# A change to a kernel

A Trainium2 kernel in raw Bass. Each change is traced through the code before it is run; then its result is given, and at the end why.

## The inputs

The reference program's inputs, by name, type and shape:

~~~text
x: float32 [8, 256, 256]
ctx_1024: float32 [8, 120, 256]
L0_ffn_w1_w: float32 [1024, 256]
L0_ffn_w1_s: float32 [1024]
L0_ffn_w2_w: float32 [1024, 256]
L0_ffn_w2_s: float32 [1024]
L0_ffn_h1_w: float32 [1024, 1024]
L0_ffn_h1_s: float32 [1024]
L0_ffn_h2_w: float32 [1024, 1024]
L0_ffn_h2_s: float32 [1024]
L0_ffn_w3_w: float32 [256, 1024]
L0_ffn_w3_s: float32 [256]
~~~

## The kernel

This version passes the check below. Parts that the changes do not touch are left out, as marked.

~~~python
import concourse.bass as bass
from concourse import mybir
from contextlib import ExitStack
NB = 8
TB = 256
D = 256
S = 120
F = 1024
NT = 4
TT = 512
NC = 2
EPS = 1e-5
# ... lines 13 to 19 left out
RING = 8
# ... lines 21 to 28 left out
def xattn_ffn(nc, x, ctx_tok, ctx_feat, w12, h1, h2, w3, cols, s3, out):
# ... lines 30 to 34 left out
    with ctx:
        def sb(name, shape, dt, where=ctx):
            return where.enter_context(nc.sbuf_tensor(name, shape, dt))
        def sem(name):
            return ctx.enter_context(nc.semaphore(name))
# ... lines 40 to 51 left out
        early = ExitStack()
        with early:
            gw = {n: sb(f"g_{n}", sh, f32, early) for n, sh in
                  (("w1", [128, 2, F]), ("w2", [128, 2, F]), ("h1", [128, 4, 4, 512]), ("h2", [128, 4, 4, 512]),
                   ("w3", [128, 8, D]))}
            gx = sb("gx", [128, 2, D], f32, early)
            gct = sb("gct", [S, D], f32, early)
            gcf = sb("gcf", [128, 2, S], f32, early)
            gst = sb("gst", [128, 2, 6], f32, early)
            gmv = sb("gmv", [128, 2, 2], f32, early)
            grs = sb("grs", [128, 2], f32, early)
            gxn = sb("gxn", [128, 2, D], f32, early)
            gxt = sb("gxt", [128, 2, TB], f32, early)
            ggl = sb("ggl", [S, TB], f32, early)
            ghh = sb("ghh", [S, TB], f32, early)
            gX = sb("gX", [128, 2, TB], f32, early)
            gSL = sb("gSL", [128, TB], f32, early)
# ... lines 69 to 74 stand in the diff
        TL = sb("TL", [128, RING, TT], f32r)
        WR = [sb(f"WR{i}", [128, 4 * 512], f32r) for i in range(WRING)]
        WB = [sb(f"WB{i}", [128, 4 * 512], bf16) for i in range(WRING)]
        W12 = sb("W12", [128, 2, 2, 2, 512], f32r)
        X = sb("X", [128, 2, 2, 2, TT], f32r)
        SLY = sb("SLY", [128, 4, TT], f32)
        SL, Y = SLY[:, 0:2, :], SLY[:, 2:4, :]
        ct = sb("ct", [128, 2, 2, D], f32)
        cf = sb("cf", [128, 2, 2, 2, S], f32)
        xn = [sb(f"xn{i}", [128, 2, 2, D], f32) for i in range(2)]
        xt = sb("xt", [128, 2, 2, TB], f32)
        gl = sb("gl", [S, 2, TB], f32)
        hh = sb("hh", [S, 2, TB], f32)
        st = sb("st", [128, 2, 4, 2, 9], f32)
        mv = sb("mv", [128, 2, 4, 2, 2], f32)
        rs = sb("rs", [128, 2, 4, 2], f32)
        wS = {n: nc.dram_tensor(f"blocks_{n}", [len(STORED), 128, 4, 512], bf16, kind="Internal").ap() for n in ("h1", "h2")}
        P = [ctx.enter_context(nc.psum_tensor(f"P{i}", [128, 512], f32)) for i in range(8)]
        s_x0 = [sem("s_in0a"), sem("s_in0b")]
        s_x = [sem(f"s_in{b}") for b in range(NB)]
# ... lines 95 to 98 left out
        s_w12 = [sem(f"s_w12{i}") for i in range(2)]
# ... lines 100 to 107 left out
        s_nm, s_keep = sem("s_nm"), [sem("s_keep0"), sem("s_keep1")]
# ... lines 109 to 113 left out
        s_tr = [sem("s_tr1"), sem("s_tr2")]
        s_xt, s_gl, s_X0 = sem("s_xt"), sem("s_gl"), sem("s_X0")
        s_s, s_o = sem("s_s"), sem("s_o")
        e_mv, e_rs, e_xn, e_tr, e_xt, e_s = (sem(f"e_{n}") for n in ("mv", "rs", "xn", "tr", "xt", "s"))
        e_gl, e_h, e_o, e_X0 = (sem(f"e_{n}") for n in ("gl", "h", "o", "X0"))
        s_h, s_x2, s_X1 = sem("s_h"), sem("s_x2"), sem("s_X1")
        s_mm1, s_sl, s_g = sem("s_mm1"), sem("s_sl"), sem("s_g")
        s_td, s_hi, s_lo, s_tf, s_pre = sem("s_td"), sem("s_hi"), sem("s_lo"), sem("s_tf"), sem("s_pre")
        s_p, s_sn, s_cd, s_ge = sem("s_p"), sem("s_sn"), sem("s_cd"), sem("s_ge")
        s_m4, s_y, s_y2, s_out = sem("s_m4"), sem("s_y"), sem("s_y2"), sem("s_out")
        s_ab, s_fl, s_fp, s_ft = sem("s_ab"), sem("s_fl"), sem("s_fp"), sem("s_ft")
        g_w, g_in, g_out = sem("g_w"), sem("g_in"), sem("g_out")
        g_st, g_mv, g_ve, g_rs, g_xn, g_tr = (sem(f"g_{n}") for n in ("st", "mv", "ve", "rs", "xn", "tr"))
        g_xt, g_s, g_gl, g_h, g_o, g_x2 = (sem(f"g_{n}") for n in ("xt", "s", "gl", "h", "o", "x2"))
        g_m, g_sl, g_A, g_B, g_C, g_m3, g_y, g_y2 = (sem(f"g_{n}") for n in ("m", "sl", "A", "B", "C", "m3", "y", "y2"))
        x_v = x.rearrange("(b p j) d -> b p j d", j=2, p=128)
        out_v = out.rearrange("(b p j) d -> b p j d", j=2, p=128)
        def side(b):
            return P[2 + b % 2]
        def piece(j):
            return P[(2, 5)[j]]
        def carried(j):
            return P[(1, 4)[j]][:, 0:D]
        def half_done(eng, j, early, n, late):
            if j == 0:
                eng.wait_ge(early, n)
            else:
                eng.wait_ge(late, 1)
        def gate_no(t, m, p=1):
            return 8 * p + m if t == 0 else 8 + 8 * t + m
        def bank1(t, i, p=1):
            return P[(TURN0 if (t, p) == (0, 0) else TURN[t % 2])[i % 6]]
        def tokens1(t, p):
            return slice(p * TB, (p + 1) * TB) if t == 0 else slice(0, TT)
        LOWER_FIRST = {(0, 2), (0, 4)} | {(1, p) for p in (0, 2, 4, 6)}
        def nth(L, s):
            return ORDER[L].index(s)
# ... lines 151 to 160 left out
        def bank(c, L, s, m):
            if L == 0 and s in (0, 5):
                return P[FIRST[m]]
            return P[SETS[(s + L) % 2][m]]
# ... lines 165 to 171 left out
        def consumed(eng, t, i, p=1):
# ... lines 173 to 199 left out
        SUMS = {1: ((0, 1), (0, 0), (0, 0), 0), 2: ((1, 1), (0, 0), (0, 0), 4), 6: ((1, 0), (0, 0), (0, 0), 8),
# ... lines 201 to 219 left out
        def tested(i):
# ... lines 221 to 228 left out
            return (xn[0], xt)[n][:, :, :, :].rearrange("p a b d -> p (a b d)")
        def reuse_upper(eng, r):
            c, L = max(at for at, n in ENTRIES.items() if n <= r)
# ... lines 232 to 235 left out
        def reuse(eng, r):
            c, L = max(at for at, n in ENTRIES.items() if n <= r)
# ... lines 238 to 243 left out
        def _(eng):
            def load_x(b):
                eng.dma_start(xs[:, 2 * b:2 * b + 2, :], x_v[b]).then_inc(s_x[b], 16)
            def load_cf(t):
                if t >= 2:
                    eng.wait_ge(s_s, 2 * (t - 1))
                eng.dma_start(cf[:, t % 2, :, :, :], ctx_feat[:, t, :, :, :]).then_inc(s_cf[t], 16)
# ... lines 251 to 259 left out
            def load_check(i):
# ... lines 261 to 272 left out
                else:
                    k, blks = divmod((i - 6) % 8, 2)
# ... lines 275 to 278 left out
            eng.dma_start(cf[:, 0, 0, :, :], ctx_feat[:, 0, 0, :, :]).then_inc(e_cf, 16)
            load_x(1)
            eng.dma_start(ct[:, 0, 0, :], ctx_tok[:, 0, :]).then_inc(e_ct, 16)
            eng.dma_start(cf[:, 0, 1, :, :], ctx_feat[:, 0, 1, :, :]).then_inc(s_cf[0], 16)
            eng.dma_start(ct[:, 0, 1, :], ctx_tok[:, 1, :]).then_inc(s_ct[0], 16)
            eng.dma_start(sc[:, :], cols).then_inc(s_sc, 16)
            eng.wait_ge(s_w12[0], 16)
            load_x(2)
            load_x(3)
            eng.wait_ge(s_w12[1], 16)
# ... lines 289 to 319 left out
            with eng.If(v != 0):
                eng.wait_ge(s_out, 16 * (NB + 2))
# ... lines 322 to 326 left out
                for b in range(NB):
# ... lines 328 to 331 left out
                    eng.dma_start(gct[:, :], ctx_tok[0:S, b, :]).then_inc(g_in, 16)
                    eng.wait_ge(g_y2, b + 1)
                    eng.dma_start(out_v[b], gx[:, :, :]).then_inc(g_out, 16)
                eng.wait_ge(g_out, 16 * NB)
            eng.wait_ge(s_out, 16 * (NB + 2))
        @block.gpsimd
        def _(eng):
# ... lines 339 to 352 left out
            def load_w12(i):
                eng.dma_start(W12[:, i, :, :, :], w12[:, i, :, :, :]).then_inc(s_w12[i], 16)
# ... lines 355 to 381 left out
                if r >= WRING:
                    reuse_upper(eng, r - WRING)
                for p in range(4):
                    if PAIRS[p][0] == L:
                        eng.wait_ge(s_S[p], 16)
                eng.dma_start(upper_place(r), wS[("h1", "h2")[L]][STORED[s]].rearrange("p k o -> p (k o)")).then_inc(s_wb[r % WRING], 16)
                if r >= WRING:
                    reuse(eng, r - WRING)
                eng.dma_start(place(r), wS[("h1", "h2")[L]][STORED[s]].rearrange("p k o -> p (k o)")).then_inc(s_w[r % WRING], 16)
            rstd_half(0, 0)
            rstd_half(0, 1)
            load_w12(0)
            rstd(0, 1)
            eng.wait_ge(s_rs[0], 2)
            eng.wait_ge(s_nm, 1)
# ... lines 397 to 405 stand in the diff
            load_upper_block(MADE, h1, BLOCK[5])
            load_block(0, h1, BLOCK[0])
            load_raw(0)
            rstd(0, 3)
            load_raw(1)
            load_raw(2)
            load_raw(3)
            rstd(1, 2)
            rstd(1, 3)
            for p in range(1, 5):
                load_sum(0, 0, p)
            load_w(0, 0, 6)
            load_w(0, 1, 0)
            for p in range(1, 5):
                load_sum(0, 1, p)
# ... lines 421 to 446 left out
            with eng.If(v != 0):
                for b in range(NB):
# ... lines 449 to 453 left out
                        eng.tensor_tensor(grs[:, :], grs[:, :], mhalf[:, :], ALU.pow).then_inc(g_rs, 1)
        @block.scalar
        def _(eng):
            def magnitude(i):
                eng.wait_ge(s_chk[i % 4], 16 * (i // 4 + 1))
                eng.activation(tested(i), tested(i), ACT.Abs).then_inc(s_ab, 1)
            def table(func):
                eng.activation(spare[:, :], mhalf[:, :], func)
            def copy_t(b):
                eng.wait_ge(s_tr[0], b + 1)
                if b >= 2:
                    eng.wait_ge(s_s, b - 1)
                eng.activation(xt[:, b % 2, :, :], side(b)[:, :].rearrange("p (c t) -> p c t", c=2),
                               ACT.Copy).then_inc(s_xt, 1)
            def act_s(b):
                eng.wait_ge(s_s, b + 1)
                if b >= 2:
                    eng.wait_ge(s_h, b - 1)
                eng.activation(gl[:, b % 2, :], side(b)[0:S, 0:TB], ACT.Gelu_apprx_tanh).then_inc(s_gl, 1)
            def first(b):
                t = b // 2
                eng.wait_ge(s_tr[1], b + 1)
                if t >= 2 and b % 2 == 0:
                    eng.wait_ge(s_mm1, 16 * t)
                eng.activation(X[:, t % 2, 0, :, (b % 2) * TB:(b % 2 + 1) * TB],
                               side(b)[:, :].rearrange("p (c t) -> p c t", c=2), ACT.Copy).then_inc(s_X0, 1)
            def copy_half(j):
                half_done(eng, j, e_tr, 1, s_tr[0])
                eng.activation(xt[:, 0, :, j * 128:(j + 1) * 128], piece(j)[:, 0:TB].rearrange("p (c t) -> p c t", c=2),
                               ACT.Copy).then_inc(e_xt if j == 0 else s_xt, 1)
            def act_half(j):
                half_done(eng, j, e_s, 1, s_s)
                eng.activation(gl[:, 0, j * 128:(j + 1) * 128], piece(j)[0:S, 0:128],
                               ACT.Gelu_apprx_tanh).then_inc(e_gl if j == 0 else s_gl, 1)
# ... lines 488 to 493 stand in the diff
                               ACT.Copy).then_inc(s_X0, 1)
            def silu(t, m, p=1):
                g = gate_no(t, m, p)
                eng.wait_ge(s_mm1, 2 * g + 1)
                if g >= 2:
                    eng.wait_ge(s_g, g - 1)
                if (t, m) == (2, 0):
                    eng.wait_ge(s_fl, 9)
                at = tokens1(t, p)
                eng.activation(SL[:, g % 2, at], bank1(t, 2 * m, p)[:, at], ACT.Silu, scale=sc[:, m:m + 1]).then_inc(s_sl, 1)
            def hi(c, L, s, kk):
                f = fill(c, L, s, kk)
                if s in PLAIN:
                    source_ready(eng, c, L, 4 * PLAIN[s][0] + kk, PLAIN[s][1])
                else:
# ... lines 509 to 512 left out
                eng.activation(TH[:, f % RING, :], operand(c, L, s, kk), ACT.Copy).then_inc(s_hi, 1)
            def hi4(c, half, k):
# ... lines 515 to 518 left out
                eng.activation(TH[:, f % RING, :], target(c, 1)[:, k, half, :], ACT.Copy, scale=SMALL).then_inc(s_hi, 1)
            def make_rounded(half):
                eng.wait_ge(s_wb[MADE], 16)
                at = slice(half * 1024, (half + 1) * 1024)
                eng.activation(WR[MADE][:, at], WB[MADE][:, at], ACT.Copy).then_inc(s_conv, 1)
            def snap(c, L, s, m):
# ... lines 525 to 528 left out
                eng.activation(tile(target(c, L), to, m), bank(c, L, s, m)[:, :], ACT.Copy).then_inc(s_sn, 1)
            def put_back(c, m):
                consumed_last(eng, 2 * c + 1, SETS[0][m])
                eng.activation(bank(c, 0, 2, m)[:, :], tile(target(c, 0), (1, 0), m), ACT.Copy).then_inc(s_pre, 1)
# ... lines 533 to 610 left out
            def layer1(t):
                for m in range(8 if t == 0 else 0):
# ... lines 613 to 615 left out
                    if m == 6:
                        copy_t(2)
                for m in range(8):
                    silu(t, m)
                    if t == 0 and m == 5:
                        copy_t(3)
                    if t == 2 and m in (3, 4):
                        copy_t(3 + m)
                    if t % 2 == 0 and m % 2 == 1:
                        hi(t // 2, 0, 0, m // 2)
                    if t % 2 == 1 and 3 <= m <= 6:
                        hi(t // 2, 0, 1, m - 3)
                    if (t, m) in BESIDE1:
                        magnitude(BESIDE1[t, m])
            table(ACT.Gelu_apprx_tanh)
            copy_half(0)
# ... lines 632 to 641 stand in the diff
            layer1(0)
            early_products(0)
            layer1(1)
            late_products(0)
            for c in range(NC):
                square(c)
                gelu(c, 1, (1, 0), 0)
                gelu(c, 1, (1, 0), 1)
                for i in range(4):
                    hi4(c, 1, 4 + i)
                    if i >= 2:
                        if c == 0:
                            copy_t(2 + i)
                        else:
                            gelu(c, 1, (1, 0), i)
                if c == 0:
                    gelu(0, 1, (1, 0), 2)
                    gelu(0, 1, (1, 0), 3)
                    act_s(4)
                    act_s(5)
                for k in range(8):
                    hi4(c, 0, k)
                if c == 0:
                    first(4)
                    first(5)
                    layer1(2)
                    early_products(1)
                    layer1(3)
                    late_products(1)
# ... lines 671 to 677 stand in the diff
                    eng.activation(ggl[:, :], P[1][0:S, 0:TB], ACT.Gelu_apprx_tanh).then_inc(g_gl, 1)
                    eng.wait_ge(g_tr, 2 * b + 2)
                    eng.activation(gX[:, :, :], P[0][:, :].rearrange("p (c t) -> p c t", c=2), ACT.Copy).then_inc(g_xt, 1)
                    for m in range(8):
                        eng.wait_ge(g_m, 24 * b + m + 1)
                        eng.activation(gSL[:, :], P[3][:, 0:TB], ACT.Silu, scale=sc[:, m:m + 1]).then_inc(g_sl, 1)
                    for n, (dst, done) in enumerate(((gB, g_B), (gA, g_C))):
                        for m in range(8):
                            eng.wait_ge(g_m, 24 * b + 8 + 8 * n + m + 1)
                            col = 16 + 8 * n + m
                            eng.activation(dst[:, m, :], P[3][:, 0:TB], ACT.Gelu, scale=sc[:, col:col + 1]).then_inc(done, 1)
        @block.vector
        def _(eng):
            def stats(norm, b):
                spread(norm, b)
                gather(norm, b)
# ... lines 694 to 703 left out
            def scale(norm, b):
                if b >= 2:
                    eng.wait_ge(s_tr[norm], b - 1)
                eng.wait_ge(s_mv[norm], b + 1)
                eng.wait_ge(s_rs[norm], b + 1)
                for j in range(2):
                    eng.tensor_scalar(xn[norm][:, b % 2, j, :], xs[:, 2 * b + j, :], mv[:, norm, b % 4, j, 0:1],
                                      rs[:, norm, b % 4, j:j + 1], ALU.subtract, ALU.mult).then_inc(s_xn[norm], 1)
# ... lines 712 to 722 left out
            def scale_half(norm, j):
                half_done(eng, j, e_mv, norm + 1, s_mv[norm])
                half_done(eng, j, e_rs, norm + 1, s_rs[norm])
                eng.tensor_scalar(xn[norm][:, 0, j, :], carried(j) if norm else xs[:, j, :], mv[:, norm, 0, j, 0:1], rs[:, norm, 0, j:j + 1],
                                  ALU.subtract, ALU.mult).then_inc(s_xn[norm], 1)
            def gate_half(j):
                half_done(eng, j, e_gl, 1, s_gl)
                at = slice(j * 128, (j + 1) * 128)
                eng.tensor_tensor(hh[:, 0, at], piece(j)[0:S, 0:128], gl[:, 0, at],
                                  ALU.mult).then_inc(e_h if j == 0 else s_h, 1)
            def first_half_0():
                eng.wait_ge(e_tr, 2)
                eng.tensor_copy(X[:, 0, 0, :, 0:128], piece(0)[:, 0:TB].rearrange("p (c t) -> p c t", c=2)).then_inc(e_X0, 1)
            def second_half(j):
                half_done(eng, j, e_X0, 1, s_X0)
                at = slice(j * 128, (j + 1) * 128)
                last = eng.tensor_tensor(X[:, 0, 1, :, at], piece(j)[:, 0:TB].rearrange("p (c t) -> p c t", c=2),
                                         X[:, 0, 0, :, at].bitcast(f32), ALU.subtract)
                if j == 1:
                    last.then_inc(s_X1, 1)
            def gate(b):
                eng.wait_ge(s_gl, b + 1)
                if b >= 2:
                    eng.wait_ge(s_o, b - 1)
                eng.tensor_tensor(hh[:, b % 2, :], side(b)[0:S, 0:TB], gl[:, b % 2, :], ALU.mult).then_inc(s_h, 1)
            def resid(b):
                add_in(b)
                stats(1, b)
            def add_in(b):
                eng.wait_ge(s_o, b + 1)
                r = xs[:, 2 * b:2 * b + 2, :]
                eng.tensor_tensor(r, side(b)[:, :].rearrange("p (j d) -> p j d", j=2), r, ALU.add).then_inc(s_x2, 1)
                eng.wait_ge(s_x2, b)
            def second(b):
                t = b // 2
                eng.wait_ge(s_X0, b + 1)
                at = slice((b % 2) * TB, (b % 2 + 1) * TB)
                eng.tensor_tensor(X[:, t % 2, 1, :, at], side(b)[:, :].rearrange("p (c t) -> p c t", c=2),
                                  X[:, t % 2, 0, :, at].bitcast(f32), ALU.subtract).then_inc(s_X1, 1)
            def both(t, m, p=1):
                g = gate_no(t, m, p)
                eng.wait_ge(s_mm1, 2 * g + 2)
                eng.wait_ge(s_sl, g + 1)
                if t == 1 and m % 4 == 0:
                    raw_left(eng, m // 4)
                at = tokens1(t, p)
                eng.scalar_tensor_tensor(out=source(t // 2, 0)[:, m, t % 2, at], in0=bank1(t, 2 * m + 1, p)[:, at],
                                         scalar=sc[:, 8 + m:9 + m], in1=SL[:, g % 2, at],
                                         op0=ALU.mult, op1=ALU.mult).then_inc(s_g, 1)
            def add(c, L, s, kk):
                one, two, to, at = SUMS[s]
# ... lines 774 to 795 left out
            def lo4(c, half, k):
# ... lines 797 to 799 left out
                eng.scalar_tensor_tensor(out=TL[:, f % RING, :], in0=target(c, 1)[:, k, half, :], scalar=SMALL,
                                         in1=TH[:, f % RING, :], op0=ALU.mult, op1=ALU.subtract).then_inc(s_lo, 1)
            def guard():
                eng.tensor_tensor(mag[:, 0:8], sc[:, 0:8], sc[:, 8:16], ALU.mult).then_inc(s_q, 1)
                eng.scalar_tensor_tensor(out=mag[:, 8:24], in0=sc[:, 16:32], scalar=-1.0, in1=sc[:, 16:32],
                                         op0=ALU.mult, op1=ALU.max).then_inc(s_qa, 1)
                eng.wait_ge(s_q, 1)
                eng.scalar_tensor_tensor(out=mag[:, 0:8], in0=mag[:, 0:8], scalar=-1.0, in1=mag[:, 0:8],
                                         op0=ALU.mult, op1=ALU.max).then_inc(s_qa, 1)
                eng.wait_ge(s_qa, 2)
                eng.tensor_reduce(most[:, :], mag[:, :].rearrange("p (v m) -> p v m", v=3), AX.X, ALU.max).then_inc(s_most, 1)
                eng.wait_ge(s_most, 1)
                for at, (low, high) in ((slice(0, 1), (2.0 ** -20, 2.0 ** -8)), (slice(1, 3), (2.0 ** -12, 0.06))):
                    n = TESTS + 2 * at.start
                    eng.tensor_scalar(fl[:, n:n + at.stop - at.start], most[:, at], high, None, ALU.is_gt).then_inc(s_gd, 1)
                    n = n + at.stop - at.start
                    eng.tensor_scalar(fl[:, n:n + at.stop - at.start], most[:, at], low, None, ALU.is_lt).then_inc(s_gd, 1)
# ... lines 817 to 837 left out
            def square(c):
                for s in range(NP):
                    if (c, s) == (1, 0):
                        guard()
                    if c == 0 and s in (2, 3):
                        stats(0, 2 + s)
# ... lines 844 to 862 left out
                    if c == 0 and s == 4:
                        stats(0, 6)
                    if c == 0 and s == 5:
                        scale(0, 5)
                    if s == 6:
# ... lines 868 to 874 left out
                        if c == 0:
                            stats(0, 7)
# ... lines 877 to 926 left out
            def last(c, half, q):
                t = 2 * c + half
                n = 4 * c + 2 * (1 - half) + q
                p = P[SETS[0][2 * (1 - half) + q]]
# ... lines 931 to 937 left out
                    eng.wait_ge(s_tf, fill4(c, half, 7) + 1)
                y = Y[:, q, :].rearrange("p (j d) -> p j d", j=2)
                eng.scalar_tensor_tensor(out=y, in0=p[:, :].rearrange("p (j d) -> p j d", j=2), scalar=1.0 / SMALL,
                                         in1=s3b[:, :].rearrange("p (j d) -> p j d", j=1).broadcast_to([128, 2, D]),
                                         op0=ALU.mult, op1=ALU.mult).then_inc(s_y, 1)
                eng.wait_ge(s_y, n + 1)
                r = xs[:, 4 * t + 2 * q:4 * t + 2 * q + 2, :]
                eng.tensor_tensor(r, y, r, ALU.add).then_inc(s_y2, 1)
            def final(j):
                eng.wait_ge(s_m4, 3 + j + 1)
                at = slice((j % 2) * D, (j % 2 + 1) * D)
                eng.scalar_tensor_tensor(out=Y[:, j // 2, at], in0=P[(SETS[0] + SETS[1])[2 + j]][:, 0:D], scalar=1.0 / SMALL,
                                         in1=s3b[:, :], op0=ALU.mult, op1=ALU.mult).then_inc(s_y, 1)
                eng.wait_ge(s_y, 6 + j + 1)
                eng.tensor_tensor(xs[:, 8 + j, :], Y[:, j // 2, at], xs[:, 8 + j, :], ALU.add).then_inc(s_y2, 1)
# ... lines 953 to 962 stand in the diff
                    if m == 7:
                        stats(0, 3)
                for m in range(8):
                    both(t, m)
                    if t == 0 and m == 1:
                        scale(0, 3)
                    if t == 2 and m < 2:
                        scale(0, 6 + m)
                    if t % 2 == 1 and 2 <= m <= 5:
                        add(t // 2, 0, 1, m - 2)
                    if t % 2 == 1 and m >= 4:
                        lo(t // 2, 0, 1, m - 4)
                    if t % 2 == 0 and m in (3, 5, 7):
                        lo(t // 2, 0, 0, m // 2 - 1)
                    if (t, m) in BESIDE1:
# ... lines 978 to 991 left out
            eng.tensor_scalar(nm[:, :], mv[:, 0, 1, :, 0], -1.0, None, ALU.mult).then_inc(s_nm, 1)
# ... lines 993 to 1005 left out
            stats(1, 1)
# ... lines 1007 to 1011 left out
            for c in range(NC):
# ... lines 1013 to 1029 left out
                    last(c, 1, 0)
                    last(c, 1, 1)
                if c == 0:
                    last(c, 0, 0)
                    last(c, 0, 1)
                    layer1(2)
                    early_products(1)
                    layer1(3)
                    late_products(1)
                else:
                    last(c, 1, 0)
                    last(c, 1, 1)
                    eng.wait_ge(s_fp, 1)
                    eng.tensor_reduce(ft[0:1, 0:1], P[SETS[1][3]][0:1, 0:TESTS + GUARDS], AX.X, ALU.max).then_inc(s_ft, 1)
                    for j in range(4):
                        final(j)
# ... lines 1046 to 1052 stand in the diff
                        if norm:
                            eng.wait_ge(g_o, b + 1)
                            eng.tensor_tensor(gx[:, :, :], P[2][:, :].rearrange("p (j d) -> p j d", j=2), gx[:, :, :], ALU.add).then_inc(g_x2, 1)
                            eng.wait_ge(g_x2, b + 1)
# ... lines 1057 to 1062 stand in the diff
                        eng.wait_ge(g_mv, n + 1)
                        eng.wait_ge(g_rs, n + 1)
                        for j in range(2):
                            eng.tensor_scalar(gxn[:, j, :], gx[:, j, :], gmv[:, j, 0:1], grs[:, j:j + 1],
                                              ALU.subtract, ALU.mult).then_inc(g_xn, 1)
                        if norm == 0:
                            eng.wait_ge(g_gl, b + 1)
                            eng.tensor_tensor(ghh[:, :], P[1][0:S, 0:TB], ggl[:, :], ALU.mult).then_inc(g_h, 1)
                    for m in range(8):
                        eng.wait_ge(g_sl, 8 * b + m + 1)
                        eng.scalar_tensor_tensor(out=gA[:, m, :], in0=P[4][:, 0:TB], scalar=sc[:, 8 + m:9 + m], in1=gSL[:, :],
                                                 op0=ALU.mult, op1=ALU.mult).then_inc(g_A, 1)
                    eng.wait_ge(g_m3, b + 1)
                    for j in range(2):
                        eng.tensor_tensor(gy[:, j, :], P[5][:, j * D:(j + 1) * D], s3b[:, :], ALU.mult).then_inc(g_y, 1)
                    eng.wait_ge(g_y, 2 * b + 2)
                    eng.tensor_tensor(gx[:, :, :], gy[:, :, :], gx[:, :, :], ALU.add).then_inc(g_y2, 1)
        @block.tensor
        def _(eng):
            def turn(norm, b):
                if norm == 0 and b >= 2:
                    eng.wait_ge(s_X1, b - 1)
                if norm == 0 and b in (4, 5):
                    gelu_done(eng, 0, 1, b, 0)
                for j in range(2):
                    if (norm, b) == (0, 1):
                        eng.wait_ge(e_xn, j + 1)
                    else:
                        eng.wait_ge(s_xn[norm], 2 * b + j + (-1 if norm == 0 else 1))
                    for c in range(2):
                        out_ = eng.transpose(side(b)[:, c * TB + j * 128:c * TB + (j + 1) * 128],
                                             xn[norm][:, b % 2, j, c * 128:(c + 1) * 128], ident[:, :])
# ... lines 1095 to 1102 stand in the diff
            def weigh(b):
                eng.wait_ge(s_ct[b // 2], 16)
                eng.wait_ge(s_h, b + 1)
                for j in range(2):
                    out_ = eng.matmul(side(b)[:, j * D:(j + 1) * D], hh[:, b % 2, j * 128:(j + 1) * 128],
                                      ct[0:S, (b // 2) % 2, b % 2, :], start=True, stop=True)
                out_.then_inc(s_o, 1)
            def first_free(t, i, p=1):
                c = t // 2
                if i >= 6:
                    consumed(eng, t, i - 6, p)
                elif (t, p) == (0, 1):
                    consumed(eng, 0, 10 + i, 0)
                elif t % 2 == 1:
                    if i < 2:
                        consumed(eng, t - 1, 14 + i)
                    else:
                        gelu_done(eng, c, 0, i - 2, 0)
                elif t == 2:
                    if i < 2:
                        gelu_done(eng, 0, 1, 6 + i, 0)
                    else:
                        eng.wait_ge(s_y, i - 1)
            def group(t, i, p=1):
                m, v = divmod(i, 2)
                at = tokens1(t, p)
                for k in range(2):
                    for h in range(2):
# ... lines 1131 to 1144 stand in the diff
                    if s == 0:
                        consumed_last(eng, 2 * c, FIRST[m])
                    if s == 5:
                        kept(eng, c, 0, 0, m)
                    if s == 1:
                        if m >= 2:
                            consumed_last(eng, 2 * c + 1, SETS[1][m])
                        else:
                            eng.wait_ge(s_X1, 4 * c + 3 + m)
                    if s == 2:
                        eng.wait_ge(s_pre, 4 * c + m + 1)
                    if s == 3:
                        kept(eng, c, 0, 1, m)
                    if s == 4:
                        kept(eng, c, 0, 2, m)
# ... lines 1160 to 1172 left out
            def product(c, L, s):
                r = entry(c, L, s)
                lower_first = (L, s) in LOWER_FIRST
                def upper(kk, m):
                    at = kk * 512 + m * 128
                    return eng.matmul(bank(c, L, s, m)[:, :], WB[r % WRING][:, at:at + 128], TH[:, fill(c, L, s, kk) % RING, :],
                                      start=(not lower_first and s in FRESH[L] and kk == 0),
                                      stop=(lower_first and kk == 3), skip_group_check=True)
                def lower(kk, m):
                    at = kk * 512 + m * 128
                    return eng.matmul(bank(c, L, s, m)[:, :], WR[r % WRING][:, at:at + 128], TL[:, fill(c, L, s, kk) % RING, :],
# ... lines 1184 to 1192 left out
                if (L, s) in ((0, 5), (0, 6)):
                    for m in range(4):
                        for kk in range(4):
# ... lines 1196 to 1199 left out
                            out_ = one(kk, m)
                            if m == 3:
                                out_.then_inc(used[0], 1)
                else:
                    for kk in range(4):
                        eng.wait_ge(ready[0], fill(c, L, s, kk) + 1)
                        for m in (2, 3, 0, 1) if (L, s, kk) == (0, 1, 0) else range(4):
                            if kk == 0:
                                bank_free(c, L, s, m)
                            out_ = one(kk, m)
                        out_.then_inc(used[0], 1)
                if (L, s) == (0, 0):
                    weigh(4 * c + 2)
                    weigh(4 * c + 3)
# ... lines 1214 to 1220 left out
                for m in range(4):
                    for kk in range(4):
                        if m == 0:
                            eng.wait_ge(ready[1], fill(c, L, s, kk) + 1)
                        out_ = two(kk, m)
                        if m == 3:
                            out_.then_inc(used[1], 1)
                        elif kk == 3:
                            out_.then_inc(s_p, 1)
            def out_bank(c, half, j):
                if (c, half) == (1, 0):
                    return P[(SETS[0] + SETS[1])[2 + j]][:, 0:D]
                return P[SETS[0][2 * (1 - half) + j // 2]][:, (j % 2) * D:(j % 2 + 1) * D]
            def layer4_upper(c, half, k, js=range(4)):
# ... lines 1235 to 1239 left out
                for j in js:
# ... lines 1241 to 1246 left out
                    out_ = eng.matmul(out_bank(c, half, j), TH[:, f % RING, j * 128:(j + 1) * 128],
                                      WB[r % WRING][:, k * D:(k + 1) * D], start=(k == 0 and (own or j % 2 == 0)),
                                      stop=False, skip_group_check=True)
                    if j == 3:
                        out_.then_inc(s_th, 1)
            def layer4_lower(c, half, k, js=range(4)):
# ... lines 1253 to 1257 left out
                for j in js:
                    out_ = eng.matmul(out_bank(c, half, j), TL[:, f % RING, j * 128:(j + 1) * 128],
                                      WR[r % WRING][:, k * D:(k + 1) * D], start=False, stop=(k == 7), skip_group_check=True)
                    if k == 7 and (j == 1 or (c, half) == (1, 0)):
                        out_.then_inc(s_m4, 1)
                    elif j == 3:
                        out_.then_inc(s_tf, 1)
            def spin(n):
                for _ in range(n):
                    eng.matmul(P[0][:, 0:256], pad[:, 0:128], pad[:, :], start=True, stop=True)
# ... lines 1268 to 1274 left out
                if t == 2 and i in (6, 8):
                    turn(0, 3 + i // 2)
                if t == 2 and i in (12, 14):
                    score(i // 2)
            def attend4(half, k, upper):
                if (half, k, upper) == (1, 3, True):
                    turn(0, 4)
                    turn(0, 5)
                if (half, k, upper) == (1, 3, False):
                    score(4)
                    score(5)
                if (half, k, upper) == (1, 6, False):
                    weigh(4)
                    weigh(5)
                if (half, k, upper) == (0, 7, True):
                    turn(1, 4)
# ... lines 1291 to 1311 stand in the diff
                            turn(0, 2)
                eng.wait_ge(s_X1, 2 * t + 2)
                for i in range(16):
                    first_free(t, i)
                    group(t, i).then_inc(s_mm1, 1)
                    attend(t, i)
            def carry_half(j):
                eng.wait_ge(s_x0[j], 16)
                eng.matmul(carried(j), ident[:, :], xs[:, j, :], start=True, stop=False)
            def turn_half(norm, j):
                eng.wait_ge(s_xn[norm], j + 1)
                for c in range(2):
                    out_ = eng.transpose(piece(j)[:, c * 128:(c + 1) * 128], xn[norm][:, 0, j, c * 128:(c + 1) * 128], ident[:, :])
                out_.then_inc(e_tr if j == 0 else s_tr[norm], 1)
            def score_half(j):
                eng.wait_ge(e_cf, 16)
                half_done(eng, j, e_xt, 1, s_xt)
                for c in range(2):
                    out_ = eng.matmul(piece(j)[0:S, 0:128], cf[:, 0, 0, c, :], xt[:, 0, c, j * 128:(j + 1) * 128],
                                      start=(c == 0), stop=(c == 1))
                out_.then_inc(e_s if j == 0 else s_s, 1)
            def weigh_half(j):
                eng.wait_ge(e_ct, 16)
                half_done(eng, j, e_h, 1, s_h)
                eng.matmul(carried(j), hh[:, 0, j * 128:(j + 1) * 128], ct[0:S, 0, 0, :],
                           start=False, stop=True).then_inc(e_o if j == 0 else s_o, 1)
            eng.wait_ge(s_pad, 1)
            spin(SPIN[0])
            eng.wait_ge(s_id, 2)
            carry_half(0)
            spin(SPIN[1])
            turn_half(0, 0)
            turn_half(0, 1)
            score_half(0)
            score_half(1)
            carry_half(1)
            weigh_half(0)
            weigh_half(1)
            turn(0, 1)
# ... lines 1351 to 1356 stand in the diff
                product(c, 0, 5)
                layer1(2 * c + 1)
                for s in ORDER[0][2:]:
                    product(c, 0, s)
                for s in ORDER[1]:
                    product(c, 1, s)
                for half in (1, 0):
                    if (c, half) == (1, 0):
                        for k in range(4):
                            layer4_upper(c, half, k)
                        for k in range(4):
                            layer4_lower(c, half, k)
                        gelu_done(eng, 1, 1, 7, 0)
                        eng.wait_ge(s_fl, TESTS)
                        eng.wait_ge(s_gd, 4)
                        eng.matmul(P[SETS[1][3]][0:1, 0:TESTS + GUARDS], ones[:, :], fl[:, :], start=True, stop=True).then_inc(s_fp, 1)
# ... lines 1373 to 1389 left out
            with eng.If(v != 0):
                eng.wait_ge(g_w, 16 * 7)
                for b in range(NB):
                    def turned(norm):
                        for j in range(2):
                            eng.wait_ge(g_xn, 4 * b + 2 * norm + j + 1)
                            for c in range(2):
                                out_ = eng.transpose(P[0][:, c * TB + j * 128:c * TB + (j + 1) * 128],
                                                     gxn[:, j, c * 128:(c + 1) * 128], ident[:, :])
                        out_.then_inc(g_tr, 1)
                    turned(0)
                    eng.wait_ge(g_xt, 2 * b + 1)
                    for c in range(2):
                        out_ = eng.matmul(P[1][0:S, 0:TB], gcf[:, c, :], gxt[:, c, :], start=(c == 0), stop=(c == 1))
                    out_.then_inc(g_s, 1)
                    eng.wait_ge(g_h, b + 1)
                    for j in range(2):
                        out_ = eng.matmul(P[2][:, j * D:(j + 1) * D], ghh[:, j * 128:(j + 1) * 128], gct[:, :], start=True, stop=True)
                    out_.then_inc(g_o, 1)
                    turned(1)
                    eng.wait_ge(g_xt, 2 * b + 2)
                    for m in range(8):
                        if m:
                            eng.wait_ge(g_A, 8 * b + m)
                        for v_, n in enumerate(("w1", "w2")):
                            for k in range(2):
                                out_ = eng.matmul(P[3 + v_][:, 0:TB], gw[n][:, k, m * 128:(m + 1) * 128], gX[:, k, :],
                                                  start=(k == 0), stop=(k == 1))
                        out_.then_inc(g_m, 1)
                    for i, (n, src, ready, done) in enumerate((("h1", gA, g_A, g_B), ("h2", gB, g_B, g_C))):
                        eng.wait_ge(ready, 8 * (b + 1))
                        for m in range(8):
                            if m:
                                eng.wait_ge(done, 8 * b + m)
                            for k in range(8):
                                blk = k // 4 + 2 * (m // 4)
                                out_ = eng.matmul(P[3][:, 0:TB], gw[n][:, k % 4, blk, (m % 4) * 128:(m % 4 + 1) * 128], src[:, k, :],
                                                  start=(k == 0), stop=(k == 7))
                            out_.then_inc(g_m, 1)
                    eng.wait_ge(g_C, 8 * (b + 1))
                    for j in range(2):
                        for k in range(8):
                            out_ = eng.matmul(P[5][:, j * D:(j + 1) * D], gA[:, k, j * 128:(j + 1) * 128], gw["w3"][:, k, :],
                                              start=(k == 0), stop=(k == 7))
                    out_.then_inc(g_m3, 1)
_INS = ["x", "ctx_tok", "ctx_feat", "w12", "h1", "h2", "w3", "cols", "s3"]
def kernel(x, ctx_1024, L0_ffn_w1_w, L0_ffn_w1_s, L0_ffn_w2_w, L0_ffn_w2_s, L0_ffn_h1_w, L0_ffn_h1_s,
# ... lines 1437 to 1447 left out
    arrays = {
        "x": np.asarray(x).reshape(NB * TB, D),
        "ctx_tok": np.pad(c.transpose(1, 0, 2), ((0, 128 - S), (0, 0), (0, 0))),
        "ctx_feat": c.reshape(NT, 2, S, 2, 128).transpose(4, 0, 1, 3, 2),
# ... lines 1452 to 1464 left out
    args.append(nc.dram_tensor("out", (NB * TB, D), mybir.dt.float32, kind="ExternalOutput").ap())
    xattn_ffn(nc, *args)
    r = run_bass_kernel_spmd(nc, [given], core_ids=[0])
    return r.results[0]["out"].reshape(NB, TB, D)
~~~

## The check

Each version is built for the chip and then run in the instruction-level simulator with its race detector on. The run must end, and the outputs must be finite and agree with the reference within bounds. A version can fail by a data race, a semaphore race, a deadlock, NaN or inf, wrong values, a read of memory that it has not written, or a refusal by the build. The simulator fills memory that was never written with NaN and refuses most reads of bytes that still belong to an earlier tile.

## Change 1, to the kernel above

~~~diff
--- before.py
+++ after.py
@@ -69,6 +69,7 @@
             gA = sb("gA", [128, 8, TB], f32, early)
             gB = sb("gB", [128, 8, TB], f32, early)
             gy = sb("gy", [128, 2, D], f32, early)
+            gz = sb("gz", [128, 1], f32, early)
         xs = sb("xs", [128, 16, D], f32)
         H = [sb("H0", [128, 8, 2, TT], f32), sb("H1", [128, 8, 2, TT], f32)]
         TH = sb("TH", [128, RING, TT], f16)
@@ -397,9 +398,9 @@
             for j in range(2):
                 eng.tensor_scalar(xn[0][:, 1, j, :], xs[:, 2 + j, :], nm[:, j:j + 1], rs[:, 0, 1, j:j + 1],
                                   ALU.add, ALU.mult).then_inc(e_xn, 1)
-            load_w12(1)
             rstd_half(1, 0)
             rstd_half(1, 1)
+            load_w12(1)
             rstd(1, 1)
             load_upper_block(0, h1, BLOCK[0])
             rstd(0, 2)
@@ -488,6 +489,10 @@
             def keep_half(j):
                 eng.wait_ge(s_xn[1], j + 1)
                 eng.activation(xs[:, j, :], carried(j), ACT.Copy).then_inc(s_keep[j], 1)
+            def copy_t_by_chunk():
+                eng.wait_ge(s_tr[0], 2)
+                for c in range(2):
+                    eng.activation(xt[:, 1, c, :], side(1)[:, c * TB:(c + 1) * TB], ACT.Copy).then_inc((e_xt, s_xt)[c], 1)
             def first_half_1():
                 eng.wait_ge(s_tr[1], 1)
                 eng.activation(X[:, 0, 0, :, 128:256], piece(1)[:, 0:TB].rearrange("p (c t) -> p c t", c=2),
@@ -632,10 +637,10 @@
             copy_half(1)
             act_half(0)
             act_half(1)
-            copy_t(1)
+            copy_t_by_chunk()
+            keep_half(0)
             act_s(1)
             first_half_1()
-            keep_half(0)
             keep_half(1)
             table(ACT.Silu)
             eng.wait_ge(s_sc, 16)
@@ -671,7 +676,7 @@
             eng.wait_ge(s_ft, 1)
             v = eng.value_load(ft[0:1, 0:1].bitcast(i32))
             with eng.If(v != 0):
-                for b in range(NB):
+                with eng.Fori(0, NB) as b:
                     eng.wait_ge(g_tr, 2 * b + 1)
                     eng.activation(gxt[:, :, :], P[0][:, :].rearrange("p (c t) -> p c t", c=2), ACT.Copy).then_inc(g_xt, 1)
                     eng.wait_ge(g_s, b + 1)
@@ -953,10 +958,11 @@
             def layer1(t):
                 for m in range(8 if t == 0 else 0):
                     both(0, m, 0)
+                    if m == 0:
+                        stats(0, 2)
                     if m == 1:
                         scale(1, 1)
-                        stats(0, 2)
-                    if m == 3:
+                    if m == 2:
                         scale(0, 2)
                     if m == 4:
                         second(1)
@@ -1046,7 +1052,7 @@
             eng.wait_ge(s_ft, 1)
             v = eng.value_load(ft[0:1, 0:1].bitcast(i32))
             with eng.If(v != 0):
-                for b in range(NB):
+                with eng.Fori(0, NB) as b:
                     eng.wait_ge(g_in, 48 * (b + 1))
                     for norm in range(2):
                         n = 2 * b + norm
@@ -1057,6 +1063,7 @@
                         for j in range(2):
                             eng.bn_stats(gst[:, j, :], gx[:, j, :]).then_inc(g_st, 1)
                         eng.wait_ge(g_st, 2 * n + 2)
+                        eng.memset(gz[:, :], 0.0)
                         for j in range(2):
                             agg = eng.bn_aggr(gmv[:, j, :], gst[:, j, :])
                         agg.then_inc(g_mv, 1)
@@ -1095,8 +1102,11 @@
                 out_.then_inc(s_tr[norm], 1)
             def score(b):
                 eng.wait_ge(s_cf[b // 2], 16)
-                eng.wait_ge(s_xt, b + 1)
+                if b != 1:
+                    eng.wait_ge(s_xt, b + 1)
                 for c in range(2):
+                    if b == 1:
+                        eng.wait_ge(*((e_xt, 2), (s_xt, 2))[c])
                     out_ = eng.matmul(side(b)[0:S, 0:TB], cf[:, (b // 2) % 2, b % 2, c, :], xt[:, b % 2, c, :],
                                       start=(c == 0), stop=(c == 1))
                 out_.then_inc(s_s, 1)
@@ -1131,14 +1141,6 @@
                         w = W12[:, m // 4, v, k, (m % 4) * 128:(m % 4 + 1) * 128]
                         out_ = eng.matmul(bank1(t, i, p)[:, at], w, X[:, t % 2, h, k, at],
                                           start=(k == 0 and h == 0), stop=(k == 1 and h == 1))
-                return out_
-            def half_group(i, h):
-                m, v = divmod(i, 2)
-                at = tokens1(0, 0)
-                for k in range(2):
-                    w = W12[:, m // 4, v, k, (m % 4) * 128:(m % 4 + 1) * 128]
-                    out_ = eng.matmul(bank1(0, i, 0)[:, at], w, X[:, 0, h, k, at],
-                                      start=(h == 0 and k == 0), stop=(h == 1 and k == 1))
                 return out_
             def bank_free(c, L, s, m):
                 if L == 0:
@@ -1291,21 +1293,15 @@
                     turn(1, 5)
             def layer1(t):
                 if t == 0:
-                    eng.wait_ge(s_w12[0], 16)
-                    eng.wait_ge(e_X0, 1)
-                    eng.wait_ge(s_X0, 1)
-                    for i in range(2):
-                        half_group(i, 0)
-                    weigh(1)
                     eng.wait_ge(s_X1, 1)
                     for i in range(16):
-                        if i == 8:
-                            eng.wait_ge(s_w12[1], 16)
+                        if i % 8 == 0:
+                            eng.wait_ge(s_w12[i // 8], 16)
+                        if i in (3, 4):
+                            eng.wait_ge(s_keep[i - 3], 1)
                         if i >= 6:
                             consumed(eng, 0, i - 6, 0)
-                        if i in (3, 4):
-                            eng.wait_ge(s_keep[i - 3], 1)
-                        (half_group(i, 1) if i < 2 else group(0, i, 0)).then_inc(s_mm1, 1)
+                        group(0, i, 0).then_inc(s_mm1, 1)
                         if i == 9:
                             turn(1, 1)
                         if i == 12:
@@ -1351,6 +1347,7 @@
             score(1)
             turn_half(1, 0)
             turn_half(1, 1)
+            weigh(1)
             for c in range(NC):
                 layer1(2 * c)
                 product(c, 0, 0)
~~~

### Trace

1. Hunks in order.
- `gz` is a new [128,1] f32 tile in the fallback scope.
- Gpsimd: `load_w12(1)` moves behind `rstd_half(1, 0)` and `rstd_half(1, 1)` (W12[:,1], `s_w12[1]`).
- Scalar: new `copy_t_by_chunk` (xt[:,1,c,:], P[3], `e_xt`, `s_xt`).
- Scalar: it replaces `copy_t(1)`, and `keep_half(0)` moves ahead of `act_s(1)`.
- Scalar and vector fallback: `for b` becomes `Fori`.
- Vector `layer1`: `stats(0, 2)` goes to m == 0 and `scale(0, 2)` to m == 2.
- Vector fallback: a memset of `gz` before `bn_aggr`.
- PE `score`: for b == 1, a wait per chunk.
- PE: `half_group` is removed, the waits of `layer1(0)` change, and `weigh(1)` moves ahead of `layer1(0)`.

2. `gz`: 4 bytes per partition, in the early scope. Its only access is `eng.memset(gz[:, :], 0.0)`. Nothing reads it, and the repeated writes are ordered by vector's own wait of `g_mv`, which the `bn_aggr` behind each memset raises. It does not touch gst or gmv, and `g_st` is still waited before `bn_aggr`. Closed by that wait of `g_mv`.

3. `load_w12(1)`: could its later issue close a cycle? The sync queue runs `eng.wait_ge(s_w12[0], 16)`, `load_x(2)`, `load_x(3)`, `eng.wait_ge(s_w12[1], 16)`. The halves of norm 1 need `e_cf`, `e_ct`, x of batch 0 and the PE's half products. Printed `cf` and `ct` loads for batch 0 stand before the first of those waits. PE reads W12[:,1] only for m >= 4, which is i >= 8, and `eng.wait_ge(s_w12[i // 8], 16)` at i = 8 covers it. At i = 0 it covers W12[:,0]. Closed.

4. Counts of the split copy. `copy_half(0)` takes `e_xt` to 1 and `copy_half(1)` takes `s_xt` to 1. The chunks, by `.then_inc((e_xt, s_xt)[c], 1)`, take `e_xt` to 2 and `s_xt` to 2. `score(1)` waits (`e_xt`, 2) for c = 0 and (`s_xt`, 2) for c = 1. `score(2)` waits `s_xt` 3, met by `copy_t(2)`, as the total per batch is still one. `score_half(0)` wants `e_xt` >= 1; the second increment needs `s_tr[0]` at 2, from `turn(0, 1)`, which PE reaches after `score_half`. The values are unambiguous. Shapes: xt[:,1,c,:] is [128,256] and the source is `side(1)[:, c * TB:(c + 1) * TB]`, also 256 columns.

5. Bytes and banks of the split copy. `side(1)` is P[2 + 1] = P[3], one [128, 512] f32 tensor, hence 2048 bytes per partition and exactly one bank. Chunk 0 reads columns 0:256, chunk 1 reads columns 256:512. The destination of `score(1)` is `side(b)[0:S, 0:TB]`, P[3] columns 0:256 on partitions 0:120. Is chunk 1's read finished before PE first writes P[3]?
For c = 0 PE passes only `e_xt` >= 2, which chunk 0's completion raises. The wait that would prove chunk 1 complete, `s_xt` >= 2, stands in the second trip of the loop, after the c = 0 matmul has been issued. `if b != 1:` removes the old wait of `s_xt` >= 2 ahead of both matmuls. `s_cf[0]` is a DMA semaphore and orders nothing with the scalar engine.

6. Can the two overlap? Scalar issues chunk 1 right behind chunk 0 with no wait between. Chunk 1 reads 256 columns over 128 partitions, while PE, released by chunk 0's completion, writes partitions 0:120 of the same bank. All four 32-partition quadrants are shared. The bytes are disjoint: chunk 0's columns have been read and chunk 1's columns are not the matmul's. By bytes alone it is sound. The Trainium skill's PSUM page, however, says a TensorE write and a ScalarE read of one bank and quadrant at once raise `PSUM_COLLISION`, even at disjoint columns, without arbitration, and that guarding must be by bank and quadrant rather than address. The suspicion stands: these accesses lack an order, and they are expected to coincide, since PE waits only for chunk 0.

7. Does anything else impose the order? PE's preceding instructions include `turn(0, 1)`, which scalar awaits, not the reverse. The `s_s` increment and `act_s(1)` come after the score. No other printed semaphore connects chunk 1 to the c = 0 matmul. For contrast, the halved stages of batch 0 use `P[(2, 5)[j]]` and `P[(1, 4)[j]]`, separate banks for the halves.

8. `keep_half(0)` earlier: it waits `s_xn[1]` >= 1, so `scale_half(1, 0)` has read P[1]. Scalar's `act_s(1)` now depends on that. If vector ran `gate(1)` ahead of `scale_half(1, 0)`, a cycle would form. The relevant vector calls, lines 993 to 1005, are left out, so no finding rests here. Writing xs[:,0,:] is still behind the same wait, and PE's i = 3 takes `s_keep[0]` before the group.

9. `weigh(1)` now sits after `turn_half(1, 1)`. It waits `s_h` >= 2, so `gate(1)` has read P[3] before the write. `first_half_1` needs `s_tr[1]` from `turn_half(1, 1)`, still ahead on PE. Of the removed waits, `e_X0` and `s_X0` are implied by `s_X1` >= 1: `second_half(0)` waits `e_X0`, `second_half(1)` waits `s_X0` and raises `s_X1`. `group(0, 0, 0)` and `group(0, 1, 0)` do all four k, h products with start on the first and stop on the last. `group` still returns `out_`, whose line remains as context. Closed.

10. Vector order: `stats(0, 2)` after `both(0, 0, 0)` needs x of batch 2, issued after `s_w12[0]` only. `scale(0, 2)` at m == 2 waits `s_tr[0]` >= 1, `s_mv[0]` >= 3, `s_rs[0]` >= 3. Gpsimd gets to `rstd(0, 2)` after `rstd(1, 1)`, whose `stats(1, 1)` precedes `layer1` on vector. `turn(1, 1)` at i = 9 needs `scale(1, 1)`, which follows `both(0, 1, 0)`; of the `consumed` waits, PE needs only those up to index 3 to get there. No cycle is visible.

11. `Fori`: b becomes a loop value used in the waits (`2 * b + 1`, `24 * b + m + 1`). The increments per trip are unchanged, so the counts agree. Whether the builder accepts such waits is not shown by the printed lines, and the verdict does not use it.

12. Ranking. The one established fault is in `score(1)`: the c = 0 matmul writes bank P[3] while chunk 1's scalar read of P[3] is unordered with it. It is met early, in batch 1's attention. The `keep_half` order and `Fori` stay unproved. The forecast is that the race detector reports a PSUM bank conflict between the scalar copy and the PE write.

Verdict before the run: it fails with a data race (chance of passing: 10 in 100).

### Result

The version failed with a data race.

~~~text
PsumBankConflict: PSUM bank conflict (core 0): PE WRITE(P3) and the earlier Activation READ(P3) both use PSUM bank 3, partitions 0-31, and nothing orders them: the earlier instruction is Activation instruction #7 and engine PE is only synchronized with Activation instructions through #6.
Prior Instruction I-504 : ACT Activation out=[dt.float32@xt_set+768:[[1024, 128], [1, 256]]] in=[dt.float32@P3_set+256:[[512, 128], [1, 256]], 0, 1, 0] func=ActivationFunctionType.Copy  update:S[s_xt]++1
Current Instruction I-3090 :  PE Matmult wait:S[e_xt]>=2 out=[dt.float32@P3_set:[[512, 120], [1, 256]]] in=[dt.float32@xt_set+512:[[1024, 128], [1, 256]], dt.float32@cf_set+240:[[960, 128], [1, 120]]] start_tensor_calc=True stop_tensor_calc=False tile_size=(128, 128) tile_position=(0, 0) 
~~~

## Trying a fix

Steps 5 and 6 found this: I-504, Activation #7, is chunk 1's `s_xt` read of P3, and I-3090 is `score(1)`'s first matmul, whose `e_xt` >= 2 covers only #6. Both chunk waits must precede that matmul; moving the score to another bank would disturb `act_s` and `gate`.

~~~diff
--- before.py
+++ after.py
@@ -1103,9 +1103,8 @@
             def score(b):
                 eng.wait_ge(s_cf[b // 2], 16)
-                if b != 1:
-                    eng.wait_ge(s_xt, b + 1)
+                if b == 1:
+                    eng.wait_ge(e_xt, 2)
+                eng.wait_ge(s_xt, b + 1)
                 for c in range(2):
-                    if b == 1:
-                        eng.wait_ge(*((e_xt, 2), (s_xt, 2))[c])
                     out_ = eng.matmul(side(b)[0:S, 0:TB], cf[:, (b // 2) % 2, b % 2, c, :], xt[:, b % 2, c, :],
                                       start=(c == 0), stop=(c == 1))
~~~

Before its first write of P3, the PE now waits for both chunk copies, so the reads of the bank are over and both halves of `xt` are written. Each count is still two, and both copies need only `turn(0, 1)`, already issued, so no cycle arises. What remains is a fault the first one hid: the earlier `keep_half(0)` against left-out vector lines, or the `Fori` loops. Passing is likely. Chance of passing: 80 in 100.

The patched version passed the check.

The run confirms the added order; the patched version was not run on a chip. The patch cures the fault but gives up the early c = 0 matmul, while the split copy stays.

"Both chunk waits must precede" is too strong: `s_xt` >= 2 alone covers chunk 1's read, and chunk 0 is earlier in the same queue. Nor is this matmul PE's "first write of P3": `turn(0, 1)` wrote that bank. No hidden fault showed.

## Why change 1 failed

The rule that decides the case is on the Trainium skill's PSUM page: accesses by different engines to one bank and quadrant need an order, even at disjoint columns. Before the change, one copy read the whole bank and one `s_xt` wait stood ahead of both matmuls.

A run on a chip would go wrong if the two coincide: the page gives an error status and mostly wrong data for colliding reads.

The trace in hindsight. The forecast of the trace was right, and steps 5 to 7 decide the case. One phrase in step 5 is wrong: PE does not "first" write P[3] in `score(1)`, since `turn(0, 1)` put the transposes there. The question it asks is about the next write.

Step 8 left open whether `gate(1)` precedes `scale_half(1, 0)`, on left-out vector lines. Step 11 left `Fori` open. The patched version keeps both parts and passed, so no deadlock arose from the `keep_half(0)` order and the build accepted the `Fori` waits. Whether the fallback loops were executed is not shown. Step 10 used `consumed`, whose body is left out; the pass is consistent with its reading.

To carry over. When one PSUM read is split in two so that a matmul may start after the first part, check which bank that matmul writes: if it is the bank still being read on the same quadrants, disjoint columns do not help, and the matmul must be ordered after the rest of that read.
